# A change to a kernel

A Trainium2 kernel in raw Bass. Each change is traced through the code before it is run; then its result is given, and at the end why.

## The inputs

From the reference program:

~~~python
kernel_name = 'mk_perceiver_d1_seqx_r4_843d24'
~~~

The reference program's inputs, by name, type and shape:

~~~text
x: float32 [32, 64, 256]
ctx_768: float32 [32, 1601, 192]
L0_xattn_Wq: float32 [256, 1024]
L0_xattn_Wkv: float32 [192, 2048]
L0_xattn_Wproj: float32 [1024, 256]
L0_xattn_bproj: float32 [256]
L0_attn_W_in: float32 [1024, 256]
L0_attn_conv_w: float32 [512, 4]
L0_attn_conv_b: float32 [512]
L0_attn_W_xproj: float32 [33, 512]
L0_attn_A_log: float32 [16]
L0_attn_D_param: float32 [512]
L0_attn_W_out: float32 [256, 512]
L0_ffn_gW1: float32 [256, 256]
L0_ffn_gb1: float32 [256]
L0_ffn_gW2: float32 [8, 256]
L0_ffn_gb2: float32 [8]
L0_ffn_eW1: float32 [8, 1024, 256]
L0_ffn_eb1: float32 [8, 1024]
L0_ffn_eW2: float32 [8, 256, 1024]
L0_ffn_eb2: float32 [8, 256]
~~~

## The kernel

This version passes the check below. Parts that the changes do not touch are left out, as marked.

~~~python
from contextlib import ExitStack
import numpy as np
import concourse.bass as bass
from concourse import mybir
F32 = mybir.dt.float32
F16 = mybir.dt.float16
ALU = mybir.AluOpType
ACT = mybir.ActivationFunctionType
AX_X = mybir.AxisListType.X
P = 128
B, T, C = 32, 64, 256
J, CTX = 1601, 192
# ... lines 13 to 23 left out
DI, DS, DC = 512, 16, 4
KD = DI // P
XD = 2 * DS + 1
E, DFF = 8, 1024
FT = DFF // P
NST = 4 * FT
def bank(psum, i, n=512):
    return psum[:, 512 * i:512 * i + n]
class LayerNorm:
    def __init__(self, nc, ctx, tag, X, ident, psum, xT, nhalf, xn=None, room=None):
        def sb(name, shape):
            return ctx.enter_context(nc.sbuf_tensor(f"{tag}_{name}", shape, F32))
        def sem(name):
            return ctx.enter_context(nc.semaphore(f"{tag}_{name}"))
        self.X, self.ident, self.psum, self.xT, self.nhalf = X, ident, psum, xT, nhalf
# ... lines 39 to 99 left out
    def turn(self, pe, g):
        pe.wait_ge(self.normed, 2 * g + 2)
        if g >= 4:
            pe.wait_ge(self.kept, g - 3)
        for n in range(2):
            for k in range(2):
                ins = pe.transpose(bank(self.psum, 4 + g % 4)[:, (2 * n + k) * P:(2 * n + k + 1) * P],
                                   self.xn[:, (2 * g + n) % self.slots, k * P:(k + 1) * P], self.ident[:, :])
        ins.then_inc(self.turned, 1)
# ... lines 109 to 127 left out
        half = Q0[:, :, :, :].rearrange("p s b n -> p (s b n)")
# ... lines 129 to 132 left out
def halves_by_column(pool, nat, cols, st, room):
    hi, lo = (v.rearrange("p (v h q e a) -> p h v q e a", v=4, h=2, q=4, e=E) for v in cols)
# ... lines 135 to 148 left out
class StateSpaceWeights:
    def __init__(self, Q0, sem):
        half = Q0[:, :, :, :].rearrange("p s b n -> p (s b n)")
        full = half.bitcast(F32)
        self.Win = full[:, 0:2048].rearrange("p (k n) -> p k n", k=2)
        self.Wx = full[:, 2048:2560].rearrange("p (k n) -> p k n", k=KD)
        self.spread = full[:, 2560:3280].rearrange("p (q n) -> p q n", q=3)
        self.cw = full[:, 3280:3296].rearrange("p (k n) -> p k n", k=KD)
        self.cb = full[:, 3296:3300]
        self.Dp = full[:, 3300:3304]
        self.eA = full[:, 3304:3305]
        self.ident16 = half[:, 6624:6752]
        self.work = full[:, 3376:3888].rearrange("p (n t) -> p n t", n=2)
        self.loaded = sem("ss_in")
    def load(self, nc, sp, a, n):
# ... lines 164 to 171 left out
        else:
            with nc.allow_non_contiguous_dma(reason="small parameters"):
                sp.dma_start(self.cb, a["convb"].rearrange("(k p) -> p k", p=P)).then_inc(self.loaded, 16)
                sp.dma_start(self.Dp, a["Dp"].rearrange("(k p) -> p k", p=P)).then_inc(self.loaded, 16)
            sp.dma_start(self.eA, a["A_log8"]).then_inc(self.loaded, 16)
            sp.dma_start(self.ident16, a["ident16"]).then_inc(self.loaded, 16)
def build(nc, a, out):
    with ExitStack() as top:
        def sem(name):
            return top.enter_context(nc.semaphore(name))
# ... lines 182 to 186 left out
        psum = top.enter_context(nc.psum_tensor("psum", [P, 8 * 512], F32))
# ... lines 188 to 192 left out
        with ExitStack() as mid:
            Q0 = tensor_in(mid)("Q0", [P, 4, 2, H * T], F16)
            ss = StateSpaceWeights(Q0, sem)
            attention(nc, a, sem, tensor_in, psum, X, ident, nhalf, xT, Q0, ss)
            room = GateRoom(Q0, sem)
            state_space(nc, a, sem, tensor_in, psum, X, ident, nhalf, xT, XS, ss, room)
            experts(nc, a, out, sem, tensor_in, psum, X, ident, nhalf, xT, room)
def attention(nc, a, sem, tensor_in, psum, X, ident, nhalf, xT, Q0, ss):
    with ExitStack() as ctx:
# ... lines 202 to 208 left out
        Q = [Q0, sb("Q1", [P, 4, 2, H * T], F16)]
# ... lines 210 to 248 left out
        CHUNKS = [(max(0, 512 * c - SB), min(J, 512 * (c + 1) - SB)) for c in range(4)]
# ... lines 250 to 378 left out
        def _(pool):
            def cut(K):
# ... lines 381 to 389 left out
                if part < 4:
                    cols = half_cols(part)
                    v = s[:, 0:cols.stop - cols.start]
                    if part < 2:
                        pool.tensor_copy(T_[:, 0, cols], v).then_inc(hi_cut, 1)
                        pool.wait_ge(hi_cut, K + 1)
                        pool.tensor_tensor(T_[:, 2, cols], v, T_[:, 0, cols], ALU.subtract).then_inc(piece_cut, 1)
                    else:
                        pool.tensor_copy(T_[:, 1, cols], v).then_inc(hi_cut, 1)
                        pool.wait_ge(hi_cut, K + 1)
                        low = slice(C1, P) if part == 2 else slice(0, C1)
                        pool.tensor_tensor(T_[low, 1, cols], v[low, :], T_[low, 1, cols], ALU.subtract).then_inc(piece_cut, 1)
                        if part == 2:
                            pool.wait_ge(piece_cut, K + 1)
                elif part < 7:
# ... lines 405 to 408 left out
                    pool.tensor_tensor(N_[:, m:m + 4, CTX:], v, N_[:, m:m + 4, 0:CTX], ALU.subtract).then_inc(piece_cut, 1)
                else:
                    pool.tensor_copy(N_[:, JT, :], s[:, 0:2 * CTX]).then_inc(hi_cut, 1)
                    pool.wait_ge(hi_cut, K + 1)
                    pool.tensor_tensor(N_[JR - 1:, JT, :], s[JR - 1:, 0:2 * CTX], N_[JR - 1:, JT, :], ALU.subtract).then_inc(rest_cut, 1)
# ... lines 414 to 424 left out
            for G in range(NT):
                p, t = divmod(G, 16)
                if t == 8:
# ... lines 428 to 430 left out
                    pool.tensor_tensor(X[:, p, :], X[:, p, :], bpr[:, :], ALU.add).then_inc(x_biased, 1)
# ... lines 432 to 438 left out
                pool.tensor_tensor(pl[G % 2][:, 0:J], prob[G % 2], ph[G % 2][:, 0:J], ALU.subtract).then_inc(lo_kept, 1)
# ... lines 440 to 443 left out
        def _(pe):
# ... lines 445 to 460 left out
            def score(G):
# ... lines 462 to 470 left out
                for c in (0, 3, 1, 2):
                    lo, hi = CHUNKS[c]
# ... lines 473 to 475 left out
                for c in range(4):
                    lo, hi = CHUNKS[c]
# ... lines 478 to 510 left out
            def project(n):
                p, half = divmod(n, 2)
                pe.wait_ge(r_kept, n + 1)
                if half == 0 and p:
                    pe.wait_ge(x_added, p)
                for j in range(4):
                    for m, (o, w) in enumerate([(0, 0), (0, 1), (1, 0)]):
                        ins = pe.matmul(psP, R[half][:, o, j, :], Wp16[:, w, 4 * half + j, :],
                                        start=(half == j == m == 0), stop=(half == 1 and j == 3 and m == 2))
                ins.then_inc(projected, 1)
# ... lines 521 to 625 left out
        def _(act):
# ... lines 627 to 648 left out
            def join_halves(G):
# ... lines 650 to 656 left out
                act.activation(ph[G % 2][:, J:], prob[G % 2][:, JT * P:last], ACT.Copy).then_inc(hi_twice, 1)
                act.activation(pl[G % 2][:, J:J + 2], prob[G % 2][:, last:J], ACT.Copy).then_inc(lo_joined, 1)
            def sum_low(G):
                act.wait_ge(summed, G + 1)
                act.wait_ge(recip, G + 1)
                act.activation(Olo[:, :], psO[:, CTX:2 * CTX], ACT.Copy, scale=rden[:, G % 4:G % 4 + 1]).then_inc(olo_kept, 1)
            def o_high(G):
# ... lines 664 to 666 left out
                act.activation(Oh[G % 2][:, 0:CTX], psT[:, 0:CTX], ACT.Copy).then_inc(o_hi, 1)
            def r_high(n):
# ... lines 669 to 671 left out
                act.activation(R[n % 2][:, 0, :, :], psM.rearrange("p (g t) -> p g t", g=4), ACT.Copy).then_inc(r_hi, 1)
            def keep_next(g):
                act.wait_ge(ln2.turned, g + 1)
                act.activation(xT[:, :, 2 * g * P:(2 * g + 2) * P].rearrange("p k (n t) -> p k n t", n=2),
                               bank(psum, g % 4).rearrange("p (n k t) -> p k n t", n=2, k=2), ACT.Copy).then_inc(ln2.kept, 1)
            def normal_rows(g):
                act.wait_ge(shifted, 1)
                act.wait_ge(ln.turned, g)
                for n in range(2):
                    pair = 2 * g + n
                    act.activation(xn[:, n, :], X[:, pair, :], ACT.Identity, bias=shift[:, pair:pair + 1],
                                   scale=ln.rstd[:, pair:pair + 1]).then_inc(ln.normed, 1)
            def keep_rows(g):
                act.wait_ge(ln.turned, g + 1)
                act.activation(xh[:, 0, :, :].rearrange("p k (n t) -> p k n t", n=2),
                               psM.rearrange("p (n k t) -> p k n t", n=2, k=2), ACT.Copy).then_inc(rows_hi, 1)
            def fold_high(n):
                act.wait_ge(wvp_done, n + 1)
                act.activation(folded(0, n), fold_bank(n), ACT.Copy).then_inc(wvp_hi, 1)
            act.wait_ge(w_in, 16)
            for half in range(2):
                w = slice(512 * half, 512 * half + 512)
                act.activation(Wq16[:, 0, :, w], Wq32[:, :, w], ACT.Copy).then_inc(wq_hi, 1)
            def wk_high(half):
                w = slice(2048 * half, 2048 * half + 2048)
                act.wait_ge(wk_in[half], 64)
                act.activation(wk_flat[:, 0, w], Wk32[:, w], ACT.Copy).then_inc(wk_hi, 1)
# ... lines 699 to 737 left out
        def _(dve):
# ... lines 739 to 746 left out
            def qk_low(n, ps=psM):
                p, g = divmod(n, HP)
                dve.wait_ge(qk_hi, n + 1)
                for c in range(2):
                    hi, lo = (Q[p % 2][:, s, :, 2 * g * T:(2 * g + 2) * T].rearrange("p b (h t) -> p h b t", h=2)
# ... lines 752 to 755 left out
            def maximum(G):
                m = 2 * (G % 2)
                for n, (lo, hi) in enumerate([(0, JH), (JH, J)]):
                    dve.wait_ge(scored, 2 * G + n + 1)
                    dve.tensor_reduce(mx[:, m + n:m + n + 1], psS[:, lo:hi], AX_X, ALU.max).then_inc(maxed, 1)
                dve.wait_ge(maxed, 2 * G + 2)
                dve.tensor_scalar(nb[:, G % 2:G % 2 + 1], mx[:, m:m + 1], mx[:, m + 1:m + 2], -SCALE,
                                  ALU.max, ALU.mult).then_inc(biased, 1)
            def high(G):
                dve.wait_ge(expd, G + 1)
                if G >= 2:
                    dve.wait_ge(hi_turned[G % 2], 16 * (G // 2))
                dve.tensor_copy(ph[G % 2][:, 0:J], prob[G % 2]).then_inc(hi_kept, 1)
# ... lines 769 to 771 left out
            def normalise(G):
# ... lines 773 to 775 left out
                dve.scalar_tensor_tensor(psT[:, 0:CTX], psO[:, 0:CTX], rden[:, G % 4:G % 4 + 1], Olo[:, :], ALU.mult,
                                         ALU.add).then_inc(normed, 1)
            def o_low(G):
# ... lines 779 to 781 left out
                dve.tensor_tensor(o[:, 2 * P:], psT[:, 0:P], o[:, 0:P], ALU.subtract).then_inc(o_kept, 1)
            def r_low(n):
                dve.wait_ge(r_hi, n + 1)
                dve.tensor_tensor(R[n % 2][:, 1, :, :], psM.rearrange("p (g t) -> p g t", g=4), R[n % 2][:, 0, :, :],
                                  ALU.subtract).then_inc(r_kept, 1)
# ... lines 787 to 789 left out
            def factors(norm, cols, done):
# ... lines 791 to 793 left out
                dve.tensor_tensor(diff, st[:, cols, 1], st[:, cols, 4], ALU.subtract).then_inc(norm.stats_done, 1)
                dve.tensor_tensor(mean, st[:, cols, 1], st[:, cols, 4], ALU.add).then_inc(norm.stats_done, 1)
                dve.tensor_tensor(var, st[:, cols, 2], st[:, cols, 5], ALU.add).then_inc(norm.stats_done, 1)
                dve.wait_ge(norm.stats_done, done + 1)
                dve.scalar_tensor_tensor(rstd, diff, 0.25, diff, ALU.mult, ALU.mult).then_inc(norm.stats_done, 1)
                dve.wait_ge(norm.stats_done, done + 4)
                dve.tensor_scalar(mean, mean, 0.5, None, ALU.mult).then_inc(norm.stats_done, 1)
                dve.scalar_tensor_tensor(diff, var, 1.0 / C, rstd, ALU.mult, ALU.add).then_inc(norm.stats_done, 1)
                dve.wait_ge(norm.stats_done, done + 6)
                dve.tensor_scalar(var, diff, EPS, None, ALU.add).then_inc(norm.var_done, 1)
            def next_rows(pairs):
                for pair in pairs:
                    dve.tensor_scalar(XN2[pair // 9][:, pair % 9, :], X[:, pair, :], ln2.mean[:, pair:pair + 1],
                                      ln2.rstd[:, pair:pair + 1], ALU.subtract, ALU.mult).then_inc(ln2.normed, 1)
# ... lines 808 to 810 left out
            def rows_low(g):
                dve.wait_ge(rows_hi, g + 1)
                hi, lo = (xh[:, h, :, :].rearrange("p k (n t) -> p k n t", n=2) for h in range(2))
                dve.tensor_tensor(lo, psM.rearrange("p (n k t) -> p k n t", n=2, k=2), hi, ALU.subtract).then_inc(rows_kept, 1)
            def wq_low(half):
                w = slice(512 * half, 512 * half + 512)
                dve.wait_ge(wq_hi, half + 1)
                dve.tensor_tensor(Wq16[:, 1, :, w], Wq32[:, :, w], Wq16[:, 0, :, w], ALU.subtract).then_inc(wq_lo, 1)
            def row_shifts():
                dve.wait_ge(ln.rstd_done, 2)
                cols = slice(2, NPAIR)
                dve.scalar_tensor_tensor(shift[:, cols], ln.mean[:, cols], -1.0, ln.rstd[:, cols], ALU.mult,
                                         ALU.mult).then_inc(shifted, 1)
            def first_rows():
                dve.wait_ge(ln.rstd_done, 1)
                for n in range(2):
                    pair = n
                    dve.tensor_scalar(xn[:, n, :], X[:, pair, :], ln.mean[:, pair:pair + 1], ln.rstd[:, pair:pair + 1],
                                      ALU.subtract, ALU.mult).then_inc(ln.normed, 1)
            def wk_low(g):
                w = slice(512 * g, 512 * g + 512)
                dve.wait_ge(wk_hi, g // 4 + 1)
                dve.tensor_tensor(wk_flat[:, 1, w], Wk32[:, w], wk_flat[:, 0, w], ALU.subtract).then_inc(wk_lo, 1)
            def fold_low(n):
                dve.wait_ge(wvp_hi, n + 1)
                dve.tensor_tensor(folded(1, n), fold_bank(n), folded(0, n), ALU.subtract).then_inc(wvp_kept, 1)
# ... lines 837 to 855 left out
            for G in range(NT + BEHIND + 5):
                p, t = divmod(G, 16)
                if G < NT:
# ... lines 859 to 865 left out
                    high(G)
# ... lines 867 to 900 left out
                if t == 6 and p:
                    dve.wait_ge(projected, 2 * p)
                    dve.wait_ge(x_biased, p)
                    dve.tensor_tensor(X[:, p - 1, :], psP, X[:, p - 1, :], ALU.add).then_inc(x_added, 1)
# ... lines 905 to 911 left out
def state_space(nc, a, sem, tensor_in, psum, X, ident, nhalf, xT, XS, ss, room):
    x_by_step = sem("x_by_step")
    x_stored = sem("x_stored")
    Dp, eA, ss_in = ss.Dp, ss.eA, ss.loaded
    GB = P // DS
    NG = B // GB
    GT = GB * T
    TB = T // 8
    WIN = (2 * GB - 1) * DS
    XR = P
    with ExitStack() as ctx:
        sb = tensor_in(ctx)
        xD = sb("xD", [P, KD, B * T])
        zs = sb("zs", [P, KD, B * T])
        Xtm = sb("Xtm", [P, NG * TB, DI], F16)
        ABC = sb("ABC", [P, 3, NG, T])
        sel = sb("sel", [P, 8, P], F16)
        sel_in = sem("sel_in")
        ea_ready = sem("ea_ready")
        dtw = sb("dtw", [P, 4, NG * T])
        wnat0 = dtw[:, :, :].rearrange("p n t -> p (n t)").rearrange("p (e n) -> p e n", e=E)
        w = [ss.work[:, n, :] for n in range(2)] + [dtw[:, n, :] for n in range(4)]
        dec = sb("dec", [P, NG, T])
# ... lines 935 to 960 stand in the diff
            spread_set = sem("spread_set")
            abc_done = sem("abc_done")
# ... lines 963 to 968 stand in the diff
                sp.dma_start(XS.rearrange("(n p) c -> p n c", p=P), X[:, :, :]).then_inc(x_stored, 16)
                by_batch = a["sel"].rearrange("(h t b) s m -> h b t s m", h=2, b=GB)
                for h in range(2):
                    for b in range(GB):
                        lo = 64 * h + 8 * b
                        sp.dma_start(sel[lo:lo + 8, :, :], by_batch[h, b]).then_inc(sel_in, 16)
                sp.wait_ge(x_stored, 16)
# ... lines 976 to 1022 stand in the diff
                    for q in range(3):
# ... lines 1024 to 1051 stand in the diff
            @block.scalar
            def _(act):
# ... lines 1054 to 1069 stand in the diff
                    act.wait_ge(dt_step, 16 * part + 1)
                    act.activation(w[1][:, cols], w[0][:, cols], ACT.Exp).then_inc(dt_exp, 1)
                def decays(part):
                    gs = PARTS[part]
                    act.wait_ge(dt_step, 16 * part + 16)
# ... lines 1075 to 1123 stand in the diff
                n = [0]
                def step(ins):
                    ins.then_inc(dt_step, 1)
                    n[0] += 1
                def last():
                    dve.wait_ge(dt_step, n[0])
# ... lines 1130 to 1141 stand in the diff
                    step(dve.reciprocal(v[3], v[2]))
                    last()
                    step(dve.tensor_tensor(v[4], v[1], v[3], ALU.mult))
# ... lines 1145 to 1158 stand in the diff
                    last()
                    step(dve.tensor_scalar(v[3], v[2], 2.0, 0.001, ALU.mult, ALU.max))
                    last()
                    step(dve.tensor_scalar(v[0], v[3], 0.1, None, ALU.min))
                    last()
                    if part == 0:
                        dve.wait_ge(ea_ready, 1)
                    step(dve.tensor_scalar(v[2], v[0], eA[:, 0:1], 20.0, ALU.mult, ALU.min))
                    step(dve.tensor_tensor(v[3], v[0], ABC[:, 0, gs, :].rearrange("p g t -> p (g t)"), ALU.mult))
                    last()
                    step(dve.tensor_scalar(v[4], v[2], 0.0, None, ALU.max))
                    step(dve.tensor_scalar(Bb[:, gs, :].rearrange("p g t -> p (g t)"), v[3], 10.0, -10.0, ALU.min, ALU.max))
                    assert n[0] == 16 * part + 16
# ... lines 1172 to 1200 stand in the diff
        m8 = sb("m8", [P, GB])
        LC = [sb(f"LC{n}", [P, NG, 4 * 5 * GB]) for n in range(2)]
        h1 = [sb(f"h1_{g}", [P, DI]) for g in range(NG)]
        h2 = [sb(f"h2_{g}", [P, DI]) for g in range(NG)]
        hs = [[sb(f"hs_{g}_{n}", [P, DI]) for n in range(2)] for g in range(NG)]
        ysb = [sb(f"ysb{n}", [P, DI]) for n in range(2)]
        zt = Xtm[:, :, :].bitcast(F32).rearrange("p (k i) c -> p k (i c)", k=KD)
        psU = [bank(psum, g) for g in range(NG)]
        psT = bank(psum, 4)
        psY = [bank(psum, 5 + n) for n in range(2)]
        LAG = 18
        def psW(p):
            return bank(psum, 7 if p < NPAIR - NG else p - NPAIR + NG, C)
# ... lines 1214 to 1218 left out
        h1_done = sem("h1_done")
        h2_done = sem("h2_done")
        clipped = sem("clipped")
# ... lines 1222 to 1228 left out
        EARLY = (T - LAG) // KD
# ... lines 1230 to 1250 left out
        def _(dve):
            dve.wait_ge(m8_in, 16)
            dve.wait_ge(cleared, 2)
            def own_c(f):
                if f >= 2:
                    dve.wait_ge(y_done, 4 * (f - 1))
                lc = LC[f % 2][:, :, :].rearrange("p g (t r) -> p g t r", r=5 * GB)[:, :, :, 0:GB]
                dve.tensor_tensor(lc, ABC[:, 1, :, 4 * f:4 * f + 4][:, :, :, None].to_broadcast([P, NG, 4, GB]),
                                  m8[:, :][:, None, None, :].to_broadcast([P, NG, 4, GB]), ALU.mult).then_inc(lc_done, 1)
            def gate(f):
                z = zs[:, :, :].rearrange("p k (g b t) -> p (k g) t b", g=NG, t=T)[:, :, 4 * f:4 * f + 4, :]
                dve.wait_ge(y_turned, f + 1)
                dve.tensor_tensor(z, psT.rearrange("p (k t b) -> p k t b", t=4, b=GB), z, ALU.mult).then_inc(gated, 1)
            def add(p):
# ... lines 1265 to 1267 left out
                dve.tensor_tensor(X[:, p, :], psW(p), X[:, p, :], ALU.add).then_inc(x2_added, 1)
            own_c(0)
            own_c(1)
            for t in range(T):
                f = t // 4
                for g in range(NG):
                    dve.wait_ge(u_done, NG * t + g + 1)
                    dve.wait_ge(h1_done, NG * t + g + 1)
                    dve.scalar_tensor_tensor(h2[g][:, :], psU[g], Bb[:, g, t:t + 1], h1[g][:, :], ALU.mult,
                                             ALU.add).then_inc(h2_done, 1)
# ... lines 1278 to 1297 left out
            def sum_hidden(n):
                c, m = divmod(n, 2)
                dve.wait_ge(gate_relu, n + 1)
                dve.tensor_reduce(room.sums[:, m, 16 * c:16 * c + 16], Hr[n % 4].rearrange("p (t b) -> p t b", b=B), AX_X,
                                  ALU.add).then_inc(gate_sum, 1)
# ... lines 1303 to 1306 left out
        def _(act):
            def copy_sums(f):
# ... lines 1309 to 1311 left out
                act.activation(ysb[f % 2][:, :], psY[f % 2], ACT.Copy).then_inc(ysb_kept, 1)
            for t in range(T):
                for g in range(NG):
                    act.wait_ge(clipped, NG * t + g + 1)
                    act.activation(h1[g][:, :], hs[g][(t + 1) % 2][:, :], ACT.Copy,
                                   scale=dec[:, g, t:t + 1]).then_inc(h1_done, 1)
# ... lines 1318 to 1320 left out
            def relu(n):
# ... lines 1322 to 1326 left out
                act.activation(Hr[n % 4], bank(psum, n % 2), ACT.Relu, bias=room.gb1[:, n % 2:n % 2 + 1])\
# ... lines 1328 to 1341 left out
        def _(pool):
# ... lines 1343 to 1346 left out
            def through(i, g):
                z, x = (v[:, :, g * GT:(g + 1) * GT].rearrange("p k (b t) -> p k b t", b=GB)[:, :, :, i * 8:i * 8 + 8]
                        for v in (zs, xD))
                o = zt[:, :, i * 8 * B:(i + 1) * 8 * B].rearrange("p k (t b) -> p k b t", b=B)[:, :, g * GB:(g + 1) * GB, :]
                pool.wait_ge(gated, 2 * i + 2)
                pool.tensor_tensor(o, z, x, ALU.add).then_inc(y_ready, 1)
# ... lines 1353 to 1361 left out
            for g in range(NG):
                through(TB - 1, g)
# ... lines 1364 to 1369 left out
        def _(pe):
            def spread_x(t):
                for g in range(NG):
                    if t:
                        pe.wait_ge(h2_done, NG * (t - 1) + g + 1)
                    pe.matmul(psU[g], sel[:, t % 8, :], Xtm[:, t // 8 + g * TB, :],
                              start=True, stop=True).then_inc(u_done, 1)
            def turn_sums(f):
# ... lines 1378 to 1380 left out
                for k in range(KD):
# ... lines 1382 to 1393 left out
                ins.then_inc(y_done, 1)
            def output(n):
                p, k = divmod(n, KD)
                if k == 0:
                    if p == 0:
                        pe.wait_ge(wout_in, 16)
                    pe.wait_ge(y_ready, 4 * (p // 2) + 4)
                    if 0 < p < NPAIR - NG:
                        pe.wait_ge(x2_added, p)
                ins = pe.matmul(psW(p), zt[:, k, p * PAIR_TOK:(p + 1) * PAIR_TOK], Wout[:, k, :],
                                start=(k == 0), stop=(k == KD - 1))
# ... lines 1405 to 1410 stand in the diff
                    spread_x(t + 1)
                if t % 4 == 2 and t >= 4:
                    turn_sums(t // 4 - 1)
                if t >= LAG:
                    output(t - LAG)
                sums(t)
            turn_sums(NHF - 1)
            for n in range(T - LAG, NPAIR * KD):
                output(n)
            pe.wait_ge(gated, NHF)
            pe.wait_ge(x2_added, NPAIR - NG)
            def hidden(c):
# ... lines 1423 to 1426 left out
                for m in range(2):
# ... lines 1428 to 1430 left out
                    for k in range(2):
                        ins = pe.matmul(bank(psum, n % 2), room.gW1[:, k, m * P:(m + 1) * P], xT[:, k, c * 512:(c + 1) * 512],
                                        start=(k == 0), stop=(k == 1))
                    ins.then_inc(gate_h, 1)
            for g in range(4):
                ln.turn(pe, g)
            hidden(0)
            ln.turn(pe, 4)
            hidden(1)
            for g in range(5, 8):
                ln.turn(pe, g)
            hidden(2)
            hidden(3)
def experts(nc, a, out, sem, tensor_in, psum, X, ident, nhalf, xT, room):
    NQ = T // 4
    with ExitStack() as ctx:
# ... lines 1447 to 1450 left out
        cols = [room.cols, [sb(f"wcol_{w}", [P, 8 * P], F16)[:, :] for w in ("hi", "lo")]]
        rows = [room.wrow, [sb(f"wrow_{w}", [P, 8 * P], F16)[:, :] for w in ("hi", "lo")]]
        whi, wlo = ([r[w].rearrange("p (u n) -> p u n", u=8) for r in rows] for w in range(2))
        hT = room.hT
        Gbd = [sb(f"Gbd{n}", [P, T, 4], F16) for n in range(2)]
        Gexp = sb("Gexp", [P, T, B], F16)
        eb1s = sb("eb1s", [P, DFF], F16)
        eb2s = sb("eb2s", [P, C], F16)
        first = sb("first", [P, 4])
        ghi = sb("ghi", [P, T], F16)
        glo = sb("glo", [P, T], F16)
# ... lines 1462 to 1485 left out
        with ExitStack() as cs:
            sbs = tensor_in(cs)
# ... lines 1488 to 1504 left out
            def _(dve):
                dve.tensor_reduce(first[:, :], ident[:, :].rearrange("p (g a) -> p a g", a=4), AX_X, ALU.add).then_inc(eb_done, 1)
                dve.wait_ge(g_mm, 1)
                dve.tensor_scalar(g32[:, :], psum[:, 1024:1024 + T], 1.0 / B, gb2[:, 0:1], ALU.mult,
                                  ALU.add).then_inc(g_step, 1)
# ... lines 1510 to 1512 left out
                dve.tensor_tensor(glo[:, :], g32[:, :], ghi[:, :], ALU.subtract).then_inc(g_step, 1)
                dve.wait_ge(g_step, 3)
                for g, cut in enumerate((ghi, glo)):
                    dve.tensor_tensor(Gbd[g][:, :, :], cut[:, :][:, :, None].to_broadcast([P, T, 4]),
                                      first[:, :][:, None, :].to_broadcast([P, T, 4]), ALU.mult).then_inc(g_step, 1)
# ... lines 1518 to 1565 left out
        def _(pe):
# ... lines 1567 to 1612 left out
            def turn(ob, G):
                pe.wait_ge(hpre_kept, 4 * ob + G + 1)
                for r in range(4):
                    ins = pe.transpose(apply_bank(G)[:, r * P:(r + 1) * P], hpre[G % 2][:, r * P:(r + 1) * P], ident[:, :])
                ins.then_inc(h_turned, 1)
# ... lines 1618 to 1664 left out
        def _(act):
# ... lines 1666 to 1670 left out
            def keep_pre(ob, G):
# ... lines 1672 to 1674 left out
                act.activation(hpre[G % 2], apply_bank(G), ACT.Copy).then_inc(hpre_kept, 1)
# ... lines 1676 to 1693 left out
        def _(dve):
# ... lines 1695 to 1698 left out
            def add(ob, Q):
# ... lines 1700 to 1703 left out
                dve.tensor_tensor(x, apply_bank(4 + Q), x, ALU.add).then_inc(added, 1)
            def bias_rows(n):
# ... lines 1706 to 1710 left out
                else:
                    dve.wait_ge(eb_done, n)
                    dve.tensor_tensor(s[64:96, :], r[64:96, :], s[64:96, :], ALU.subtract).then_inc(eb_done, 1)
            def gate_rows(q):
                rows = slice(32 * q, 32 * q + 32)
                dve.tensor_scalar(Gexp[rows, :, :], (ghi, glo, ghi)[q][rows, :][:, :, None].to_broadcast([32, T, B]),
                                  first[rows, 0:1], None, ALU.mult).then_inc(g_rows, 1)
# ... lines 1718 to 1730 left out
def kernel(**inputs):
# ... lines 1732 to 1746 left out
    Wx = np.concatenate([WxT[:, :2 * DS], np.repeat(WxT[:, 2 * DS:], P - 2 * DS, axis=1)], axis=1)
    spread = np.zeros((P, 3, P + side), np.float32)
# ... lines 1749 to 1755 left out
    arrays = {
# ... lines 1757 to 1764 left out
        "Wx": Wx, "spread": spread, "A_log8": np.tile(given["attn_A_log"], P // DS).reshape(P, 1), "Dp": given["attn_D_param"],
# ... lines 1766 to 1779 left out
~~~

## The check

Each version is built for the chip and then run in the instruction-level simulator with its race detector on. The run must end, and the outputs must be finite and agree with the reference within bounds. A version can fail by a data race, a semaphore race, a deadlock, NaN or inf, wrong values, a read of memory that it has not written, or a refusal by the build. The simulator fills memory that was never written with NaN and refuses most reads of bytes that still belong to an earlier tile.

## Change 1, to the kernel above

~~~diff
--- before.py
+++ after.py
@@ -935,26 +935,29 @@
         Bb = sb("Bb", [P, NG, T])
         dt_step = sem("dt_step")
         dt_exp = sem("dt_exp")
+        x_turned = [sem(f"x_turned{n}") for n in range(2)]
         with ExitStack() as cs:
             sbs = tensor_in(cs)
-            Win, Wx, spread, cw, cb, ident16 = ss.Win, ss.Wx, ss.spread, ss.cw, ss.cb, ss.ident16
+            Win, Wx, spread, cw, cb = ss.Win, ss.Wx, ss.spread, ss.cw, ss.cb
             xd = sbs("xd", [XR, 2, NG, GB, T], F16)
             spread16 = sbs("spread16", [XR, 3, WIN], F16)
             xpad = sbs("xpad", [P, KD, GB, DC - 1 + T])
             xc = sbs("xc", [P, KD, GT])
             xs = [sbs(f"xs{n}", [P, KD, GT]) for n in range(2)]
-            x16 = sbs("x16", [P, KD, TB, 2, 8 * GB], F16)
-            in_done = sem("in_done")
+            x16_first = sbs("x16", [P, KD, TB, 2, 8 * GB], F16)
+            x16_last = xpad[:, :, :, :].rearrange("p k b t -> p (k b t)").bitcast(F16)[:, 0:KD * TB * P]
+            x16_last = x16_last.rearrange("p (k c h n) -> p k c h n", k=KD, c=TB, h=2)
+            x_in_done = sem("x_in_done")
+            z_in_done = sem("z_in_done")
             x_copied = sem("x_copied")
+            tapped = sem("tapped")
             taps = sem("taps")
             z_sig = sem("z_sig")
             x_sig = sem("x_sig")
             xs_done = sem("xs_done")
             zs_done = sem("zs_done")
             x_hi = sem("x16_hi")
-            x_lo = sem("x16_lo")
-            x_turned = sem("x_turned")
-            xtm_kept = sem("xtm_kept")
+            x_lo = [sem(f"x16_lo{n}") for n in range(2)]
             xd_done = sem("xd_done")
             xd_hi = sem("xd_hi")
             xd_kept = sem("xd_kept")
@@ -963,6 +966,10 @@
             abc_kept = sem("abc_kept")
             PARTS = (slice(0, NG - 1), slice(NG - 1, NG))
             pad_set = sem("pad_set")
+            psD = bank(psum, 4)[0:XR, 0:GT]
+            psABC = psum[:, 0:3 * NG * T]
+            def x16(g):
+                return x16_last if g == NG - 1 else x16_first[:, :, :, :, :]
             block = cs.enter_context(nc.Block())
             @block.sync
             def _(sp):
@@ -976,47 +983,38 @@
                 rows = XS.rearrange("(b q j) c -> j b q c", q=T // 4, j=4)
                 for j in range(4):
                     sp.dma_start(X[32 * j:32 * j + 32, :, :], rows[j]).then_inc(x_by_step, 16)
+                for g in range(NG):
+                    for k in (2, 3, 0, 1):
+                        sp.wait_ge(x_lo[k // 2], 2 * g + k % 2 + 1)
+                        sp.dma_start_transpose(Xtm[:, g * TB:(g + 1) * TB, k * P:(k + 1) * P],
+                                               x16(g)[:, k].rearrange("p c h n -> p (c h n)")).then_inc(x_turned[g % 2], 16)
             def low(engine, g, tiles):
                 engine.wait_ge(x_hi, g + 1)
                 for k in tiles:
-                    v = x16[:, k, :, :, :].rearrange("p c h (b t) -> p h b c t", b=GB)
-                    ins = engine.tensor_tensor(v[:, 1], xs[g % 2][:, k, :].rearrange("p (b c t) -> p b c t", b=GB, c=TB),
-                                               v[:, 0], ALU.subtract)
-                ins.then_inc(x_lo, 1)
+                    v = x16(g)[:, k].rearrange("p c h (b t) -> p h b c t", b=GB)
+                    engine.tensor_tensor(v[:, 1], xs[g % 2][:, k, :].rearrange("p (b c t) -> p b c t", b=GB, c=TB),
+                                         v[:, 0], ALU.subtract).then_inc(x_lo[k // 2], 1)
             @block.tensor
             def _(pe):
                 def project(g, m):
                     if m == 0 and g:
                         pe.wait_ge(x_copied, g)
-                    if m == 0 and g >= 2:
-                        pe.wait_ge(xtm_kept, 4 * (g - 1))
+                        pe.wait_ge(tapped, KD * g)
                     if m == 1 and g:
                         pe.wait_ge(zs_done, g)
                     for k in (2, 3, 0, 1):
-                        if m == 0 and g >= 2 and k == 0:
-                            pe.wait_ge(xd_kept, g - 1)
+                        if m == 1 and g and k == 0:
+                            pe.wait_ge(xd_kept, g)
                         for half in range(2):
                             ins = pe.matmul(bank(psum, 4 * m + k),
                                             Win[:, half, (4 * m + k) * P:(4 * m + k + 1) * P],
                                             xT[:, half, g * GT:(g + 1) * GT], start=(half == 0), stop=(half == 1))
-                    ins.then_inc(in_done, 1)
-                def turn(g, q):
-                    half = bank(psum, 1 + q % 3).bitcast(F16)
-                    if q == 0:
-                        pe.wait_ge(x_lo, 2 * g + 2)
-                    if q == 3:
-                        pe.wait_ge(xtm_kept, 4 * g + 1)
-                    for n in range(2):
-                        for k in range(KD):
-                            ins = pe.transpose(half[:, (4 * n + k) * P:(4 * n + k + 1) * P],
-                                               x16[:, k, 2 * q + n, :, :].rearrange("p h n -> p (h n)"), ident16[:, :])
-                    ins.then_inc(x_turned, 1)
+                    ins.then_inc((x_in_done, z_in_done)[m], 1)
                 def dbl(g):
-                    if g:
-                        pe.wait_ge(xd_kept, g)
+                    pe.wait_ge(xs_done, g + 1)
+                    pe.wait_ge(zs_done, g + 1)
                     for k in range(KD):
-                        ins = pe.matmul(psum[0:XR, 0:GT], Wx[:, k, :], xs[g % 2][:, k, :], start=(k == 0),
-                                        stop=(k == KD - 1))
+                        ins = pe.matmul(psD, Wx[:, k, :], xs[g % 2][:, k, :], start=(k == 0), stop=(k == KD - 1))
                     ins.then_inc(xd_done, 1)
                 def spread_dbl(part):
                     gs = PARTS[part]
@@ -1024,28 +1022,26 @@
                         for b in range(GB):
                             lo = (GB - 1 - b) * DS
                             for h in range(2):
-                                ins = pe.matmul(psum[:, 2048 + q * NG * T + gs.start * T:2048 + q * NG * T + gs.stop * T],
+                                ins = pe.matmul(psABC[:, q * NG * T + gs.start * T:q * NG * T + gs.stop * T],
                                                 spread16[:, q, lo:lo + P], xd[:, h, gs, b, :],
                                                 start=(b == h == 0), stop=(b == GB - 1 and h == 1))
                     ins.then_inc(abc_done, 1)
                 pe.wait_ge(ss_in, 128)
                 project(0, 0)
-                for g in range(NG + 1):
-                    if g < NG:
-                        project(g, 1)
-                    else:
+                project(0, 1)
+                project(1, 0)
+                for g in range(NG):
+                    dbl(g)
+                    if g + 1 < NG:
+                        project(g + 1, 1)
+                    if g + 2 < NG:
+                        project(g + 2, 0)
+                    if g == NG - 2:
                         pe.wait_ge(xd_kept, NG - 1)
-                        pe.wait_ge(zs_done, NG)
                         pe.wait_ge(spread_set, 1)
+                        pe.wait_ge(x_copied, NG)
+                        pe.wait_ge(tapped, KD * NG)
                         spread_dbl(0)
-                    if g:
-                        pe.wait_ge(x_copied, min(g + 1, NG))
-                        for q in range(3):
-                            turn(g - 1, q)
-                        dbl(g - 1)
-                        turn(g - 1, 3)
-                    if g + 1 < NG:
-                        project(g + 1, 0)
                 pe.wait_ge(xd_kept, NG)
                 pe.wait_ge(abc_kept, 1)
                 spread_dbl(1)
@@ -1054,16 +1050,36 @@
                 act.wait_ge(ss_in, 128)
                 act.wait_ge(pad_set, 1)
                 def copy_x(g):
-                    act.wait_ge(in_done, 2 * g + 1)
+                    act.wait_ge(x_in_done, g + 1)
                     if g:
-                        act.wait_ge(taps, 16 * g)
+                        act.wait_ge(taps, 12 * g)
                     act.activation(xpad[:, :, :, DC - 1:],
                                    psum[:, 0:2048].rearrange("p (k b t) -> p k b t", k=KD, b=GB),
                                    ACT.Copy).then_inc(x_copied, 1)
+                def own_tap(g):
+                    if g:
+                        act.wait_ge(xs_done, g)
+                    for k in range(KD):
+                        act.activation(xc[:, k, :], bank(psum, k), ACT.Identity, bias=cb[:, k:k + 1],
+                                       scale=cw[:, k, DC - 1:DC]).then_inc(tapped, 1)
+                def high(g):
+                    act.wait_ge(xs_done, g + 1)
+                    if 0 < g < NG - 1:
+                        act.wait_ge(x_turned[(g - 1) % 2], 64 * ((g - 1) // 2 + 1))
+                    for k in range(KD):
+                        ins = act.activation(x16(g)[:, k, :, 0, :].rearrange("p c (b t) -> p b c t", b=GB),
+                                             xs[g % 2][:, k, :].rearrange("p (b c t) -> p b c t", b=GB, c=TB), ACT.Copy)
+                    ins.then_inc(x_hi, 1)
+                def small_high(g):
+                    act.wait_ge(xd_done, g + 1)
+                    act.activation(xd[:, 0, g, :, :].rearrange("p b t -> p (b t)"), psD, ACT.Copy).then_inc(xd_hi, 1)
+                def scaled(g, tiles):
+                    for k in tiles:
+                        act.activation(xD[:, k, g * GT:(g + 1) * GT], xs[g % 2][:, k, :], ACT.Copy, scale=Dp[:, k:k + 1])
                 def copy_abc(part):
                     gs = PARTS[part]
                     act.wait_ge(abc_done, part + 1)
-                    act.activation(ABC[:, :, gs, :], psum[:, 2048:2048 + 3 * NG * T].rearrange("p (q g t) -> p q g t", q=3, g=NG)[:, :, gs, :],
+                    act.activation(ABC[:, :, gs, :], psABC.rearrange("p (q g t) -> p q g t", q=3, g=NG)[:, :, gs, :],
                                    ACT.Copy).then_inc(abc_kept, 1)
                 def dt_exponential(part):
                     cols = slice(PARTS[part].start * T, PARTS[part].stop * T)
@@ -1075,49 +1091,41 @@
                     act.activation(dec[:, gs, :].rearrange("p g t -> p (g t)"), w[4][:, gs.start * T:gs.stop * T], ACT.Exp,
                                    scale=-1.0).then_inc(dt_exp, 1)
                 copy_x(0)
+                own_tap(0)
                 act.activation(spread16[:, :, :], spread[:, :, :], ACT.Copy).then_inc(spread_set, 1)
-                for g in range(NG + 1):
-                    if g < NG:
-                        act.wait_ge(in_done, 2 * g + 2)
-                        act.activation(zs[:, :, g * GT:(g + 1) * GT], psum[:, 2048:].rearrange("p (k n) -> p k n", k=KD),
-                                       ACT.Sigmoid).then_inc(z_sig, 1)
-                    if g == NG:
-                        act.activation(eA[:, :], eA[:, :], ACT.Exp).then_inc(ea_ready, 1)
-                        copy_abc(0)
-                        dt_exponential(0)
+                for g in range(NG):
                     if g:
-                        for q in range(4):
-                            if q == 3:
-                                act.wait_ge(xd_done, g)
-                                act.activation(xd[:, 0, g - 1, :, :].rearrange("p b t -> p (b t)"), psum[0:XR, 0:GT],
-                                               ACT.Copy).then_inc(xd_hi, 1)
-                            act.wait_ge(x_turned, 4 * (g - 1) + q + 1)
-                            act.activation(Xtm[:, (g - 1) * TB + 2 * q:(g - 1) * TB + 2 * q + 2, :].rearrange("p a c -> p (a c)"),
-                                           bank(psum, 1 + q % 3).bitcast(F16), ACT.Copy).then_inc(xtm_kept, 1)
-                    if g < NG:
-                        act.wait_ge(taps, 16 * g + 16)
-                        if g >= 2:
-                            act.wait_ge(xd_done, g - 1)
-                            act.wait_ge(x_lo, 2 * g - 2)
-                        act.activation(xs[g % 2][:, :, :], xc[:, :, :], ACT.Sigmoid).then_inc(x_sig, 1)
+                        small_high(g - 1)
+                        high(g - 1)
+                        scaled(g - 1, range(KD))
+                    act.wait_ge(z_in_done, g + 1)
+                    act.activation(zs[:, :, g * GT:(g + 1) * GT], psum[:, 2048:].rearrange("p (k n) -> p k n", k=KD),
+                                   ACT.Sigmoid).then_inc(z_sig, 1)
+                    act.wait_ge(taps, 12 * g + 12)
+                    if g >= 2:
+                        act.wait_ge(xd_done, g - 1)
+                        for v in x_lo:
+                            act.wait_ge(v, 2 * (g - 1))
+                    act.activation(xs[g % 2][:, :, :], xc[:, :, :], ACT.Sigmoid).then_inc(x_sig, 1)
                     if g + 1 < NG:
                         copy_x(g + 1)
-                    if g < NG:
-                        act.wait_ge(xs_done, g + 1)
-                        for k in range(KD):
-                            ins = act.activation(x16[:, k, :, 0, :].rearrange("p c (b t) -> p b c t", b=GB),
-                                                 xs[g % 2][:, k, :].rearrange("p (b c t) -> p b c t", b=GB, c=TB), ACT.Copy)
-                        ins.then_inc(x_hi, 1)
-                        for k in range(KD):
-                            act.activation(xD[:, k, g * GT:(g + 1) * GT], xs[g % 2][:, k, :], ACT.Copy, scale=Dp[:, k:k + 1])
+                        own_tap(g + 1)
+                copy_abc(0)
+                act.activation(eA[:, :], eA[:, :], ACT.Exp).then_inc(ea_ready, 1)
+                dt_exponential(0)
+                high(NG - 1)
+                scaled(NG - 1, (0, 1))
+                small_high(NG - 1)
+                copy_abc(1)
                 decays(0)
-                copy_abc(1)
                 dt_exponential(1)
                 decays(1)
+                scaled(NG - 1, (2, 3))
             @block.gpsimd
             def _(pool):
                 pool.memset(xpad[:, :, :, 0:DC - 1], 0.0).then_inc(pad_set, 1)
-                for g in range(NG):
+                pool.wait_ge(taps, 12 * NG)
+                for g in (NG - 2, NG - 1):
                     low(pool, g, (0, 1))
             @block.vector
             def _(dve):
@@ -1130,12 +1138,14 @@
                 def small_low(g):
                     dve.wait_ge(xd_hi, g + 1)
                     hi, lo = (xd[:, h, g, :, :].rearrange("p b t -> p (b t)") for h in range(2))
-                    dve.tensor_tensor(lo, psum[0:XR, 0:GT], hi, ALU.subtract).then_inc(xd_kept, 1)
-                def step_sizes(part, between=None):
+                    dve.tensor_tensor(lo, psD, hi, ALU.subtract).then_inc(xd_kept, 1)
+                def step_sizes(part):
                     gs = PARTS[part]
                     v = [x[:, gs.start * T:gs.stop * T] for x in w]
                     dve.wait_ge(abc_kept, part + 1)
                     step(dve.tensor_scalar(v[0], ABC[:, 2, gs, :].rearrange("p g t -> p (g t)"), 0.0, None, ALU.min))
+                    if part == 0:
+                        low(dve, NG - 2, (2, 3))
                     dve.wait_ge(dt_exp, 2 * part + 1)
                     step(dve.tensor_scalar(v[2], v[1], 2.0, None, ALU.add))
                     last()
@@ -1145,14 +1155,16 @@
                     last()
                     step(dve.tensor_tensor(v[5], v[4], v[4], ALU.mult))
                     last()
+                    if part == 0:
+                        low(dve, NG - 1, (2, 3))
                     step(dve.tensor_scalar(v[2], v[5], 1.0 / 9, 1.0 / 7, ALU.mult, ALU.add))
                     last()
                     step(dve.tensor_tensor(v[3], v[2], v[5], ALU.mult))
                     last()
                     step(dve.scalar_tensor_tensor(v[2], v[3], 1.0 / 5, v[5], ALU.add, ALU.mult))
                     last()
-                    if between is not None:
-                        small_low(between)
+                    if part == 0:
+                        small_low(NG - 1)
                     step(dve.scalar_tensor_tensor(v[3], v[2], 1.0 / 3, v[5], ALU.add, ALU.mult))
                     last()
                     step(dve.scalar_tensor_tensor(v[2], v[3], 1.0, v[4], ALU.add, ALU.mult))
@@ -1172,29 +1184,26 @@
                 dve.wait_ge(ss_in, 128)
                 for g in range(NG):
                     dve.wait_ge(x_copied, g + 1)
-                    if g:
-                        dve.wait_ge(xs_done, g)
-                    for k in range(KD):
-                        dve.tensor_scalar(xc[:, k, :].rearrange("p (b t) -> p b t", b=GB), xpad[:, k, :, DC - 1:],
-                                          cw[:, k, DC - 1:DC], cb[:, k:k + 1], ALU.mult, ALU.add).then_inc(taps, 1)
                     for j in range(DC - 1):
-                        if j == 1 and g:
-                            low(dve, g - 1, (2, 3))
                         for k in range(KD):
-                            dve.wait_ge(taps, 16 * g + 4 * j + k + 1)
+                            if j == 0:
+                                dve.wait_ge(tapped, KD * g + k + 1)
+                            else:
+                                dve.wait_ge(taps, 12 * g + 4 * (j - 1) + k + 1)
                             v = xc[:, k, :].rearrange("p (b t) -> p b t", b=GB)
                             dve.scalar_tensor_tensor(v, xpad[:, k, :, j:j + T], cw[:, k, j:j + 1], v, ALU.mult,
                                                      ALU.add).then_inc(taps, 1)
+                        if j == 0 and g:
+                            small_low(g - 1)
                     dve.wait_ge(z_sig, g + 1)
                     z = zs[:, :, g * GT:(g + 1) * GT]
                     dve.tensor_tensor(z, psum[:, 2048:].rearrange("p (k n) -> p k n", k=KD), z, ALU.mult)\
                        .then_inc(zs_done, 1)
-                    if g:
-                        small_low(g - 1)
                     dve.wait_ge(x_sig, g + 1)
                     dve.tensor_tensor(xs[g % 2][:, :, :], xc[:, :, :], xs[g % 2][:, :, :], ALU.mult).then_inc(xs_done, 1)
-                low(dve, NG - 1, (2, 3))
-                step_sizes(0, NG - 1)
+                    if 0 < g < NG - 1:
+                        low(dve, g - 1, range(KD))
+                step_sizes(0)
                 step_sizes(1)
         NHF = T // 4
         Wout = sb("Wout", [P, KD, C])
@@ -1405,6 +1414,8 @@
                 if k == KD - 1:
                     ins.then_inc(out_done, 1)
             pe.wait_ge(sel_in, 16 * 2 * GB)
+            for v in x_turned:
+                pe.wait_ge(v, 64 * (NG // 2))
             spread_x(0)
             for t in range(T):
                 if t + 1 < T:
~~~

### Trace

1. Hunks, in order.
 - Declarations: `x_turned` becomes two semaphores in the outer scope. `x16_last` views `xpad`. `in_done` splits in two; `tapped` is new; `x_lo` becomes two; `xtm_kept` goes.
 - `psD` is bank 4, `psABC` is psum columns 0:768 (banks 0 and 1).
 - SP: 16 `dma_start_transpose` from `x16(g)` into `Xtm`. `low` increments per tile.
 - PE: `turn` removed, order rewritten.
 - Act: `own_tap`, `high`, `small_high`, `scaled`; new tail.
 - Pool: low halves only for groups 2 and 3. DVE: 12 taps per group, lows and `small_low` moved.
 - Second block: PE waits `x_turned` before `spread_x(0)`.

2. Sizes. GB=8, NG=4, GT=512, TB=8, KD=4. `x16_first` has 4·8·2·64 = 4096 fp16, 8192 bytes. `xpad` has 4·8·67 = 2144 fp32 = 4288 fp16, so the slice `0:KD*TB*P` = 4096 fits. The allocations in this scope do not grow.

3. Are the transposes legal? Source [128, 1024] fp16 in SBUF, destination [128, 8, 128] fp16 in SBUF, issued on SP. The Trainium skill (DMA) asks for HWDGE, 2-byte data, an SBUF destination and partitions in multiples of 16. All hold. The printed block has one transposing stream, so the cross-stream corruption warning does not apply.

4. PE, first trips. `project(0,0)`, `project(0,1)`, then `project(1,0)` after `x_copied` 1 and `tapped` 4. `dbl(0)` waits `xs_done` 1 and `zs_done` 1, so bank 4 has been read. `project(1,1)` writes banks 6 and 7, then waits `xd_kept` 1 before bank 4; DVE gives that in trip 1, after its j=0 taps, from `xd_hi` 1. Act's trip 1 begins with `small_high(0)`. No cycle.

5. Middle trip, g=2. Act: `small_high(1)` needs `dbl(1)`; `high(1)` needs `x_turned[0]` at 64, hence four transposes, hence `low(dve, 0, range(KD))` at the end of DVE trip 1, which needs `x_hi` 1 from Act's trip 1. Before overwriting `xs[0]`, Act waits `xd_done` 1 and both `x_lo` at 2. `scaled(0)` ran earlier on Act, ahead of the `z_sig` 2 that DVE awaits before trip 2's taps, and Act awaits those taps. Closed.

6. Last trip, g=3. `high(2)` waits `x_turned[1]` at 64, from `low(1)` in DVE trip 2. `project(3,1)` needs `xd_kept` 3, from DVE trip 3. PE then has `x_copied` 4 and `tapped` 16 and writes banks 0 and 1: every Act read of those banks is over, and DVE no longer reads them. The q blocks start at 0, 256 and 512, so none crosses a bank. Part 1 clears bits only after `abc_kept` 1.

7. Tail cycle? Act: `copy_abc(0)`, `dt_exponential(0)` on `dt_step` 1, `high(3)`, `small_high(3)` on `dbl(3)`, `copy_abc(1)`. The last needs `xd_kept` 4, which DVE gives inside `step_sizes(0)` after `low(3)`, whose `x_hi` 4 precedes it on Act. `ea_ready` comes earlier still. `dt_exp` reaches 1, 2, 3, 4 in the order waited for. The step count stays 16 per part. It ends.

8. Could `x_lo[0]` mix DVE and Pool increments? DVE gives values 1 to 4 for groups 0 and 1; Pool starts after `taps` 48 and `x_hi` 3. `high(2)`, which raises `x_hi` to 3, waits for group 1's transposes and thus `x_lo` at 4. Ordered. In `x_turned`, group 2 cannot add to index 0 before Act has passed 64, because `high(2)` follows `high(1)`.

9. Is `x16_last` safe against `xpad` inside the block? Act waits `taps` 48 in trip 3 before `high(3)`, so all taps have read `xpad`. The Pool memset was awaited through `pad_set`. Pool and DVE lows wait `x_hi` 4. Safe.

10. Who awaits the last transposes before their source memory is reused? Groups 2 and 3 reach 128 on the two semaphores. Act's waits stop at 64 on each. The only wait for 128 is `pe.wait_ge(v, 64 * (NG // 2))`, in the second block. `x16` and `xpad` belong to `cs`, which has closed by then, while `Wout`, `m8`, `LC`, `h1` and the rest are allocated afterwards.

11. Do the bytes meet? With stack-like reuse, `cs` offsets are: `xd` 0 to 8192, `spread16` to 9632, `xpad` to 18208, `xc` to 26400, `xs` to 42784, `x16` to 50976. In the second scope: `Wout` 4096, `m8` to 4128, `LC` (fp32 if that is the default, 2·2560) to 9248, `h1` 9248 to 17440, `h2` to 25632, `hs` to 42016, `ysb` to 46112. So `h1` lies over `x16_last` (9632 to 17824), and `ysb` over `x16_first`.

12. `ysb` is written after PE's `sums`, which follow PE's `x_turned` wait: ordered. `h1` is not. Act's t=0 trip does `act.wait_ge(clipped, NG * t + g + 1)` and writes `h1[g]`. Its `clipped` counts 1 to 4 cannot come from `h2`, since `h2` needs `h1_done`; they must come from initial work that does not depend on `u_done`. PE's wait therefore does not hold back Act's first `h1` writes.

13. Does something else order them? `x_turned` is a new name with no other wait, so hidden unchanged lines cannot await it. SP only issues the transposes; the Trainium skill states that the completion semaphore is the ordering an author has for a DMA, and that drain concerns an engine going idle. Whether the end of `nc.Block()` waits for outstanding DMAs is not shown. The passing code awaits `sel_in`, raised in the first block, on PE in the second, which fits a block end that does not complete DMAs.

14. In time the last transpose is issued around DVE's middle of `step_sizes(0)`, with all of `step_sizes(1)` still to come, so values would probably survive. A detector working on order rather than time would still see group 3's reads of `x16_last` unordered with Act's `h1` writes.

15. Weighing. The compute ordering, banks, counts and aliasing inside the block close. The remaining fault is the release of `x16` and `xpad` with transposes in flight, guarded on PE alone while Act overwrites the bytes. It rests on the allocator's layout and on the block end not awaiting DMAs. The forecast is a data race, with passing the main alternative.

Verdict before the run: it fails with a data race (chance of passing: 42 in 100).

### Result

The version failed with a data race.

~~~text
RaceCondition: Single-core race (core 0)
WRITE(h1_0) without proper synchronization with prior op READ(xpad) that updates x_turned1 to 112, but this WRITE only waited on x_turned1 >= 64. The prior op is SDMA packets on HWDGE queue of SP (qSPDynamicHW) engines 0,1,2,3,4,5,6,7,8,9,10,11,12,13,14,15 (#1242 on engine 0).
Prior Instruction I-31594 :  SP DmaTransposeAnt wait:S[x16_lo0]>=7 out=[dt.float16@Xtm_set+12288:[[16384, 128], [512, 8], [1, 128]]] in=[dt.float16@xpad_set:[[4288, 128], [1, 1024]]] tile_src_rows=16 tile_src_cols=128  update:S[x_turned1]+=16
Current Instruction I-33116 : ACT Activation wait:S[clipped]>=1 out=[dt.float32@h1_0_set:[[512, 128], [1, 512]]] in=[dt.float32@hs_0_1_set:[[512, 128], [1, 512]], 0, dt.float32@dec_set:[[256, 128], [1, 1]], 0] func=ActivationFunctionType.Copy  update:S[h1_done]++1
~~~

## Trying a fix

Steps 10 to 14 found this fault. A group 3 transpose, `x_turned1` reaching 112, reads `x16_last` in `xpad`; Act's `h1_0` write knows only 64, its `high(2)` wait. The repair awaits both counts of 128 before `cs` memory is reused; on SP inside the block, it covers every later writer.

~~~diff
--- before.py
+++ after.py
@@ -989,4 +989,6 @@
                         sp.dma_start_transpose(Xtm[:, g * TB:(g + 1) * TB, k * P:(k + 1) * P],
                                                x16(g)[:, k].rearrange("p c h n -> p (c h n)")).then_inc(x_turned[g % 2], 16)
+                for v in x_turned:
+                    sp.wait_ge(v, 64 * (NG // 2))
             def low(engine, g, tiles):
                 engine.wait_ge(x_hi, g + 1)
~~~

Each semaphore gets two groups of four transposes, 4 * 16 * 2 = 128, so SP's new waits can be met and hold nothing that the transposes need. They close the fault if the block's end orders the other engines behind SP, which the reuse of compute buffers from `cs` suggests but no printed line shows. No space is added. A later race or a wrong value from the transposes, hidden so far, is the remaining risk. Chance of passing: 82 in 100.

The patched version passed the check.

The run confirms that SP's waits for 128 close the reported race, and that the block's end orders the other engines behind SP, which the forecast left open. It was not run on a chip. The patch cures the fault and keeps the change. It gives up any overlap of the last transposes with the second block. PE's own wait for 128 is now redundant.

## Why change 1 failed

The Trainium skill's DMA page decides this: a DMA's full completion count shows that it is done, and an engine that overwrites its source bytes must be ordered after the DMA's completion, here by that count. Before the change, PE transposes and Act copies filled `Xtm` inside the block, and `act.wait_ge(x_turned, 4 * (g - 1) + q + 1)` followed every one of them, so no DMA read `x16` or `xpad` at the block's end.

The order is missing on a chip too, where an early `h1` write would corrupt `Xtm`. Whether timing would expose it was not tested.

The trace in hindsight. The forecast was right, and steps 10 to 12 decided it. One premise is false: step 13 calls `x_turned` a new name with no other wait, but the first kernel had a semaphore of that name, and Act waits on it at 64 in `high`. Its conclusion stands, since no printed line besides PE's awaits 128. Step 11 rested on an assumed stack-like layout, and step 12 on left-out lines that raise `clipped`; the message confirms both where it matters. The doubt in step 13 is settled for the checker: the block's end does not complete SP's outstanding transposes, yet the patched version passed, so it does order the engines behind a wait made inside the block. Step 14's "values would probably survive" is a guess that no run tests.

To carry over. When compute copies are replaced by DMAs that read a scoped buffer, check that their final semaphore count is awaited before the scope's bytes are reused by any engine. A wait on the engine that consumes the destination does not protect the source from other engines whose writes are not ordered behind that wait.
